# A change to a kernel

A Trainium2 kernel in raw Bass. Each change is traced through the code before it is run; then its result is given, and at the end why.

## The inputs

From the reference program:

~~~python
kernel_name = 'mk_adj_ffn_d4_adj_r2_86b6fa'
~~~

The reference program's inputs, by name, type and shape:

~~~text
x: float32 [1354, 256]
adj: float32 [1354, 1354]
L0_gnn_W: float32 [256, 256]
L0_gnn_b: float32 [256]
L0_ffn_Wg: float32 [256, 8]
L0_ffn_W1: float32 [8, 256, 512]
L0_ffn_b1: float32 [8, 512]
L0_ffn_W2: float32 [8, 512, 256]
L0_ffn_b2: float32 [8, 256]
L1_ffn_gate_w: float32 [8, 256]
L1_ffn_gate_b: float32 [8]
L1_ffn_sw1: float32 [2, 1024, 256]
L1_ffn_sb1: float32 [2, 1024]
L1_ffn_sw2: float32 [2, 256, 1024]
L1_ffn_sb2: float32 [2, 256]
L1_ffn_rw1: float32 [8, 1024, 256]
L1_ffn_rb1: float32 [8, 1024]
L1_ffn_rw2: float32 [8, 256, 1024]
L1_ffn_rb2: float32 [8, 256]
L2_gnn_W_node: float32 [256, 256]
L2_gnn_b_node: float32 [256]
L2_gnn_K: float32 [4, 256, 256]
L2_gnn_A_self: float32 [4, 256]
L2_gnn_A_neigh: float32 [4, 256]
L2_ffn_in_proj_w: float32 [1024, 256]
L2_ffn_conv_w: float32 [512, 1, 4]
L2_ffn_conv_b: float32 [512]
L2_ffn_x_proj_w: float32 [48, 512]
L2_ffn_dt_proj_w: float32 [512, 16]
L2_ffn_dt_proj_b: float32 [512]
L2_ffn_A_log: float32 [512, 16]
L2_ffn_D_skip: float32 [512]
L2_ffn_out_proj_w: float32 [256, 512]
L2_ffn_moe_w1: float32 [2, 512, 256]
L2_ffn_moe_b1: float32 [2, 512]
L2_ffn_moe_w2: float32 [2, 256, 512]
L2_ffn_moe_b2: float32 [2, 256]
L3_gnn_W_sa: float32 [256, 256]
L3_gnn_a_sa: float32 [1, 512]
L3_gnn_W_gcnb: float32 [256, 256]
L3_gnn_b_gcnb: float32 [256]
L3_gnn_Wa: float32 [1, 512]
L3_gnn_ba: float32 [1]
L3_gnn_Wb: float32 [1, 512]
L3_gnn_bb: float32 [1]
L3_ffn_Wr: float32 [256, 8]
L3_ffn_W1: float32 [8, 256, 1024]
L3_ffn_b1: float32 [8, 1024]
L3_ffn_W2: float32 [8, 1024, 256]
L3_ffn_b2: float32 [8, 256]
~~~

## The kernel

This version passes the check below. Parts that the changes do not touch are left out, as marked.

~~~python
from contextlib import ExitStack
# ... lines 2 to 7 stand in the diff
P = 128
N = 1354
D = 256
KD = D // P
NT = -(-N // P)
LAST = N - (NT - 1) * P
CW = 512
NC = -(-N // CW)
TPC = CW // P
XC = D + 4
# ... lines 18 to 26 left out
H_BANKS, Y_BANKS = 4, 2
CHUNK_W = [min(CW, N - c * CW) for c in range(NC)]
CHUNK_T = [range(c * TPC, min((c + 1) * TPC, NT)) for c in range(NC)]
def rows(t):
    return P if t < NT - 1 else LAST
FFN = {"f0": (8, 4), "f1": (10, 8), "f2": (2, 4), "f3": (8, 8)}
T_ITEMS = KD * NC
# ... lines 34 to 50 left out
H0, Y0 = {}, {}
_h = _y = 0
for _name, _nh, _ny in STAGES:
    H0[_name], Y0[_name] = _h, _y
# ... lines 55 to 60 stand in the diff
def build(nc, a, out):
    ctx = ExitStack()
# ... lines 63 to 82 stand in the diff
        bias0 = sb("bias0", [P, D])
        bias3 = sb("bias3", [P, D])
# ... lines 85 to 92 left out
        malog = sb("malog", [P, DB * DS])
        mA = sb("mA", [P, DB * DS])
# ... lines 95 to 100 stand in the diff
        gmx = sb("gmx", [P, NT])
        gsum = sb("gsum", [P, NT])
# ... lines 103 to 112 left out
        tmp = sb("tmp", [P, 2, D])
        xT3 = xT[:, :].rearrange("p (k n) -> p k n", k=KD)
# ... lines 115 to 136 stand in the diff
                        for i in range(3)]
        o += 3 * DB * MW
# ... lines 139 to 152 left out
        psH = [ctx.enter_context(nc.psum_tensor(f"psH{i}", [P, 512], F32)) for i in range(H_BANKS)]
        psY = [ctx.enter_context(nc.psum_tensor(f"psY{i}", [P, 512], F32)) for i in range(Y_BANKS)]
        psM = [ctx.enter_context(nc.psum_tensor(f"psM{i}", [P, 512], F32)) for i in range(2)]
        psB, psC = psY, psM
        x_in = sem("x_in")
        adj_in = [sem(f"adj_in{j}") for j in range(NT)]
        const_in = sem("const_in")
# ... lines 160 to 166 stand in the diff
        y_used = sem("y_used")
        chain = sem("chain")
# ... lines 169 to 174 left out
        b_added = sem("b_added")
# ... lines 176 to 204 left out
        block = ctx.enter_context(nc.Block())
        @block.sync
        def _(sp):
# ... lines 208 to 232 stand in the diff
            load_rest("f1")
            load_first("f2", "f1")
            load_first("f3", "f2")
            load_rest("f3")
            sp.wait_ge(y_used, Y_BANKS + Y_END)
            sp.dma_start(out[0:(NT - 1) * P, :].rearrange("(t p) d -> p t d", p=P), x[:, 0:NT - 1, :]).then_inc(out_done, DMA)
            sp.dma_start(out[(NT - 1) * P:N, :], x[0:LAST, NT - 1, :]).then_inc(out_done, DMA)
            sp.wait_ge(out_done, 2 * DMA)
        @block.gpsimd
        def _(pool):
            n_const = 0
            for dst, key in ((ident[:, :], "ident"), (ones[:, :], "ones"), (before[:, :], "before"), (wgate[:, :, :, :], "wgate"),
                             (bnode[:, :], "bnode"), (mcw[:, :, :], "mcw"), (mcb[:, :], "mcb"), (mdb[:, :], "mdb"),
                             (mds[:, :], "mds"), (malog[:, :], "malog")):
                pool.dma_start(dst, a[key]).then_inc(const_in, DMA)
                n_const += 1
            for dst, key, w in ((bias0[:, :], "bias0", D), (bias3[:, :], "bias3", D), (bgate[:, :], "bgate", 8), (bab[:, :], "bab", 2)):
                pool.dma_start(dst, a[key].broadcast_to([P, w])).then_inc(const_in, DMA)
                n_const += 1
            assert n_const == N_CONST
            pool.dma_start(g0w, a["g0w"]).then_inc(gw_in, DMA)
            pool.wait_ge(part_done, 1)
            pool.wait_ge(y_used, Y_BANKS + Y0["f0"])
# ... lines 256 to 270 stand in the diff
            pe.sem_inc(y_done, 1)
            pe.wait_ge(const_in, DMA * N_CONST)
            def transposes(src, stage, ln):
                pe.wait_ge(ln_out, LN[ln] + 1)
                i = H0[stage]
                for k in range(KD):
                    for c in range(NC):
                        pe.wait_ge(h_used, i + 1)
# ... lines 279 to 281 left out
                        last.then_inc(h_done, 1)
                        i += 1
                pe.wait_ge(h_used, H_BANKS + i)
            def gate_logits(stage):
                g = GATE[stage]
                for t in range(NT):
                    for k in range(KD):
                        last = nc.tensor.matmul(psM[0][:, t * 8:(t + 1) * 8], xT3[:, k, t * P:(t + 1) * P],
                                                wgate[:, g, k, :], start=(k == 0), stop=(k == KD - 1))
# ... lines 291 to 335 stand in the diff
                    for j in range(NT):
                        last = nc.tensor.matmul(psY[y % Y_BANKS][0:rows(t), 0:cols],
                                                src[0:rows(j), j, t * P - off:t * P - off + rows(t)],
                                                values[0:rows(j), j, 0:cols], start=(j == 0), stop=(j == NT - 1))
                    last.then_inc(y_done, 1)
                    y += 1
                return y
            def project(y, src3, w3, blocks, cols):
                for t in range(NT):
                    pe.wait_ge(y_used, y + 1)
# ... lines 346 to 348 left out
                    last.then_inc(y_done, 1)
# ... lines 350 to 353 left out
            for c in range(NC):
                pe.wait_ge(h_used, i + 1)
                for j in range(NT):
                    pe.wait_ge(adj_in[j], DMA)
                    last = nc.tensor.matmul(psH[i % H_BANKS][:, 0:CHUNK_W[c]], ones[:, :],
                                            adj3[:, j, c * CW:c * CW + CHUNK_W[c]], start=(j == 0), stop=(j == NT - 1))
                last.then_inc(h_done, 1)
                i += 1
            pe.wait_ge(gw_in, DMA)
# ... lines 363 to 370 left out
            for c in range(NC):
                pe.wait_ge(blk, c + 1)
                y = attend(y, CHUNK_T[c], block3[c % 2], c * CW, xn, D + 1)
            transposes(xn, "t_f1", "f1")
# ... lines 375 to 381 stand in the diff
                    pe.wait_ge(h_used, i + 1)
                    for k in range(KD):
                        last = nc.tensor.matmul(psH[i % H_BANKS][:, 0:CHUNK_W[c]], g2n[:, k, k2 * P:(k2 + 1) * P],
                                                xT3[:, k, c * CW:c * CW + CHUNK_W[c]], start=(k == 0), stop=(k == KD - 1))
                    last.then_inc(h_done, 1)
                    i += 1
            pe.wait_ge(h_used, H_BANKS + i)
# ... lines 389 to 395 left out
            pe.wait_ge(mw_in, 4 * DMA)
            i = H0["mamba_in"] + T_ITEMS
            for d in range(DB):
                for c in range(NC):
                    pe.wait_ge(h_used, i + 1)
# ... lines 401 to 414 left out
            with pe.Fori(0, NC) as c:
# ... lines 416 to 431 left out
                pe.wait_ge(h_used, c * (2 * DB) + (H_BANKS + i))
# ... lines 433 to 448 left out
            pe.wait_ge(m_y, NC + 1)
            project(Y0["mamba_out"], xs, mwo, DB, D)
            transposes(xh, "t_f2", "f2")
            ffn("f2")
            transposes(xn, "g3", "g3")
            pe.wait_ge(gw_in, 8 * DMA)
            for k2 in range(KD):
                for k in range(KD):
                    last = nc.tensor.matmul(psM[0][:, 2 * k2:2 * k2 + 2], g3t[:, k, k2 * P:(k2 + 1) * P], g3a[:, k, :],
                                            start=(k == 0), stop=(k == KD - 1))
            last.then_inc(a_done, 1)
# ... lines 460 to 462 left out
            for c in range(NC):
                pe.wait_ge(h_used, i + 1)
# ... lines 465 to 467 left out
                last.then_inc(h_done, 1)
# ... lines 469 to 471 left out
            pe.wait_ge(adj_again, DMA)
# ... lines 473 to 480 left out
        def _(act):
            act.sem_inc(h_used, H_BANKS)
            n_own = [0]
            def own(ins):
                n_own[0] += 1
                ins.then_inc(act_chain, 1)
                act.wait_ge(act_chain, n_own[0])
            def ln_root(ln):
                act.wait_ge(ln_var, LN[ln] + 1)
                nc.scalar.activation(std[:, :], var[:, :], ACT.Sqrt).then_inc(ln_std, 1)
# ... lines 491 to 542 stand in the diff
            take_transposes("g2")
            i = H0["g2"] + T_ITEMS
# ... lines 545 to 558 left out
            def silu_of(d):
                act.wait_ge(conv_done, d + 1)
                nc.scalar.activation(xs[:, d, :], cacc[d % 2], ACT.Silu, bias=mcb[:, d:d + 1]).then_inc(xs_ready, 1)
# ... lines 562 to 576 left out
            with act.Fori(0, NC) as c:
                i = H0["mamba_scan"]
                act.wait_ge(m_y, c + 1)
                nc.scalar.activation(dbcc[:, :], dbc[:, bass.ds(c * MW, MW)], ACT.Copy).then_inc(m_dbc, 1)
                for d in range(DB):
                    act.wait_ge(h_done, c * (2 * DB) + (i + d + 1))
                    nc.scalar.activation(delta[:, d, :], psH[(i + d) % H_BANKS][:, 0:MW], ACT.Abs, bias=mdb[:, d:d + 1])\
                        .then_inc(act_chain, 1)
                    nc.scalar.activation(u[:, d, :], psH[(i + d) % H_BANKS][:, 0:MW], ACT.Relu, bias=mdb[:, d:d + 1])\
                        .then_inc(h_used, 1)
                act.wait_ge(act_chain, c * DB + (n_own[0] + DB))
                nc.scalar.activation(delta[:, :, :], delta[:, :, :], ACT.Exp, scale=-1.0).then_inc(sp_ready, 1)
                for d in range(DB):
                    act.wait_ge(h_done, c * (2 * DB) + (i + DB + d + 1))
                    nc.scalar.activation(zg[:, d, :], psH[(i + DB + d) % H_BANKS][:, 0:MW], ACT.Silu).then_inc(h_used, 1)
                act.wait_ge(m_chain, c * M_CHAIN + (len(LOG1P) + 1))
                for n in range(DS):
                    act.wait_ge(m_hc, c * DS + (n + 1))
                    for d in range(DB):
# ... lines 596 to 603 stand in the diff
            for c in range(NC):
                take(H0["g3"] + T_ITEMS + c, row[:, c * CW:c * CW + CHUNK_W[c]], CHUNK_W[c])
            for c in range(NC):
                act.wait_ge(blk_raw, NC + c + 1)
                b = block3[c % 2][:, :, 0:CHUNK_W[c]]
                nc.scalar.activation(b, b, ACT.Exp, scale=-1.0).then_inc(blk_exp, 1)
# ... lines 610 to 625 stand in the diff
            tt, ts, stt = nc.vector.tensor_tensor, nc.vector.tensor_scalar, nc.vector.scalar_tensor_tensor
            def own(ins):
                n_own[0] += 1
                ins.then_inc(chain, 1)
                dve.wait_ge(chain, n_own[0])
            def layernorm(src, dst, ln):
# ... lines 632 to 637 left out
                ts(var[:, :], mv[:, :, 1], EPS, None, ALU.add).then_inc(ln_var, 1)
                dve.wait_ge(ln_std, LN[ln] + 1)
                own(nc.vector.reciprocal(rstd[:, :], std[:, :]))
                for t in range(NT):
# ... lines 642 to 652 stand in the diff
                def per_token(v):
                    return v[:, :].unsqueeze(2).broadcast_to([P, NT, 8])
                if biased:
                    own(tt(lg[:, :, :], logits, wide(bgate[:, :], NT, 8), ALU.add))
                else:
                    own(nc.vector.tensor_copy(lg[:, :, :], logits))
                own(nc.vector.tensor_reduce(gmx[:, :], lg[:, :, :], AX_X, ALU.max))
                tt(lg[:, :, :], lg[:, :, :], per_token(gmx), ALU.subtract).then_inc(g_shift, 1)
                dve.wait_ge(g_exp, g + 1)
                own(nc.vector.tensor_reduce(gsum[:, :], pr[:, :, :], AX_X, ALU.add))
                own(nc.vector.reciprocal(gsum[:, :], gsum[:, :]))
                own(tt(pr[:, :, :], pr[:, :, :], per_token(gsum), ALU.mult))
                c0, c1 = (v.rearrange("p (t e f) -> p t e f", e=8, f=8) for v in cmp)
                pf = pr[:, :, :].unsqueeze(2).broadcast_to([P, NT, 8, 8])
                pe_ = pr[:, :, :].unsqueeze(3).broadcast_to([P, NT, 8, 8])
                tt(c0, pf, pe_, ALU.is_gt)
                own(tt(c1, pf, pe_, ALU.is_equal))
                c1f = cmp[1].rearrange("p (t e) -> p t e", e=64)
                own(tt(c1f, c1f, wide(before[:, :], NT, 64), ALU.mult))
                own(tt(cmp[0], cmp[0], cmp[1], ALU.add))
                own(nc.vector.tensor_reduce(rank[:, :, :], c0, AX_X, ALU.add))
                own(stt(gates[:, :, 0:8], rank[:, :, :], 2.0, pr[:, :, :], ALU.is_lt, ALU.mult))
                if renorm:
# ... lines 676 to 708 stand in the diff
            dve.wait_ge(const_in, DMA * N_CONST)
            dve.wait_ge(adj_in[0], DMA)
            ts(cnt, adj3[:, 0, :], 0.0, None, ALU.is_gt)
            own(nc.vector.tensor_copy(mxp, adj3[:, 0, :]))
            for j in range(1, NT):
                dve.wait_ge(adj_in[j], DMA)
# ... lines 715 to 720 stand in the diff
                r = rows(t)
                own(tt(dscr[0:r, 0:r], rsum[0:r, t * P:t * P + r], ident[0:r, 0:r], ALU.mult))
                own(nc.vector.tensor_reduce(deg[0:r, t:t + 1], dscr[0:r, 0:r], AX_X, ALU.add))
            ts(dinv[:, :], deg[:, :], 1e-35, None, ALU.max).then_inc(deg_max, 1)
# ... lines 725 to 728 left out
            for t in range(NT):
                dve.wait_ge(y_done, y + 2)
                ts(V3[0:rows(t), t, 0:D], psY[y % Y_BANKS][0:rows(t), 0:D], dinv[0:rows(t), t:t + 1], None, ALU.mult).then_inc(y_used, 1)
                y += 1
            dve.wait_ge(y_used, Y_BANKS + y)
            dve.sem_inc(v_ready, 1)
            for t in range(NT):
                r = rows(t)
                dve.wait_ge(y_done, y + 2)
                stt(tmp[0:r, t % 2, :], psY[y % Y_BANKS][0:r, 0:D], dinv[0:r, t:t + 1], bias0[0:r, :], ALU.mult, ALU.add).then_inc(y_used, 1)
                y += 1
                dve.wait_ge(y_used, Y_BANKS + y)
# ... lines 741 to 750 stand in the diff
            own(nc.vector.reciprocal(nB, nB))
            def block1(c):
# ... lines 753 to 755 left out
                tt(b, b, av, ALU.add).then_inc(blk, 1)
            def take1(c):
                for t in CHUNK_T[c]:
                    r, y = rows(t), Y0["g1"] + t
                    dve.wait_ge(y_done, y + 2)
                    own(nc.vector.reciprocal(rc[0:r, 0, 0:1], psY[y % Y_BANKS][0:r, D:D + 1]))
                    stt(x[0:r, t, :], psY[y % Y_BANKS][0:r, 0:D], rc[0:r, 0, 0:1], x[0:r, t, :], ALU.mult, ALU.add).then_inc(y_used, 1)
                    dve.wait_ge(y_used, Y_BANKS + y + 1)
            block1(0)
            block1(1)
# ... lines 766 to 774 stand in the diff
            dve.wait_ge(gw_in, 3 * DMA)
            own(tt(g2k[:, 0], g2k[:, 0], g2k[:, 1], ALU.add))
            own(tt(g2k[:, 0], g2k[:, 0], g2k[:, 2], ALU.add))
            own(tt(g2k[:, 0], g2k[:, 0], g2k[:, 3], ALU.add))
            ts(g2k[:, 0], g2k[:, 0], 0.25, None, ALU.mult).then_inc(kmean, 1)
            own(ts(row[:, 0:N], row[:, 0:N], -1.0, 1.0, ALU.mult, ALU.add))
            own(ts(row[:, 0:N], row[:, 0:N], NEG, None, ALU.mult))
            def block2(c):
                b, w = block3[c % 2][:, :, 0:CHUNK_W[c]], CHUNK_W[c]
                own(ts(b, adj3[:, :, c * CW:c * CW + w], -1.0, 1.0, ALU.mult, ALU.add))
                stt(b, b, NEG, wide(row[:, c * CW:c * CW + w], NT, w), ALU.mult, ALU.subtract).then_inc(blk_raw, 1)
            def take2(c):
                for t in CHUNK_T[c]:
                    r, y = rows(t), Y0["g2"] + NT + t
                    dve.wait_ge(y_done, y + 2)
                    own(nc.vector.reciprocal(rc[0:r, 0, 0:1], psY[y % Y_BANKS][0:r, D:D + 1]))
                    ts(tmp[0:r, 0, :], psY[y % Y_BANKS][0:r, 0:D], rc[0:r, 0, 0:1], 0.0, ALU.mult, ALU.max).then_inc(y_used, 1)
                    dve.wait_ge(y_used, Y_BANKS + y + 1)
# ... lines 793 to 796 left out
            for t in range(NT):
                dve.wait_ge(y_done, y + 2)
# ... lines 799 to 825 left out
            with dve.Fori(0, NC) as c:
# ... lines 827 to 837 left out
                for n in range(DS):
# ... lines 839 to 848 left out
                    tt(hC[n % 2], hS, wide(psC[n % 2][:, 0:MW], DB, MW), ALU.mult).then_inc(m_hc, 1)
                dve.wait_ge(m_acc, c * DS + DS)
                for d in range(DB):
                    last = stt(dBx[:, d, :], xs[:, d, bass.ds(c * MW, MW)], mds[:, d:d + 1],
                               psH[(H0["mamba_scan"] + d) % H_BANKS][:, 0:MW], ALU.mult, ALU.add)
# ... lines 854 to 859 stand in the diff
                tt(xh[0:r, t, :], psY[y % Y_BANKS][0:r, 0:D], xh[0:r, t, :], ALU.add).then_inc(y_used, 1)
            all_taken("f2")
# ... lines 862 to 870 stand in the diff
            for t in range(NT):
                dve.wait_ge(y_done, y + 2)
                nc.vector.tensor_copy(V3[0:rows(t), t, 0:D + 2], psY[y % Y_BANKS][0:rows(t), 0:D + 2]).then_inc(y_used, 1)
                y += 1
            for t in range(NT):
                r = rows(t)
                dve.wait_ge(y_done, y + 2)
                nc.vector.tensor_copy(xn[0:r, t, 0:D], psY[y % Y_BANKS][0:r, 0:D])
                nc.vector.tensor_copy(xn[0:r, t, D + 1:XC], psY[y % Y_BANKS][0:r, D + 1:XC]).then_inc(y_used, 1)
                y += 1
            dve.wait_ge(y_used, Y_BANKS + y)
            dve.sem_inc(v_ready, 1)
            dve.wait_ge(h_used, H_BANKS + H0["g3"] + T_ITEMS + NC)
            dve.wait_ge(adj_again, DMA)
            def block3_(c):
                b, w = block3[c % 2][:, :, 0:CHUNK_W[c]], CHUNK_W[c]
                own(tt(b, wide(row[:, c * CW:c * CW + w], NT, w), xn[:, :, D + 1:D + 2].broadcast_to([P, NT, w]), ALU.add))
                stt(b, b, 0.01, b, ALU.mult, ALU.max).then_inc(blk_raw, 1)
# ... lines 889 to 899 left out
            def take_a(c):
                for t in CHUNK_T[c]:
                    r, y = rows(t), ya + NT + t
                    dve.wait_ge(y_done, y + 2)
# ... lines 904 to 907 left out
                    stt(XB[0:r, t, :], psY[y % Y_BANKS][0:r, 0:D], rc[0:r, t % 2, 0:1], XB[0:r, t, :], ALU.mult, ALU.add).then_inc(y_used, 1)
# ... lines 909 to 914 left out
            dve.wait_ge(y_used, Y_BANKS + ya + NT)
            own(tt(sig[:, :, :], sig[:, :, :], wide(bab[:, :], NT, 2), ALU.add))
            dve.sem_inc(za_ready, 1)
            mask3(1)
            dve.wait_ge(za_sig, 1)
            take_a(0)
# ... lines 921 to 926 stand in the diff
            dve.wait_ge(fin_sig, 1)
# ... lines 928 to 934 stand in the diff
         -0.13674769705756462, 0.07836166802050314, -0.02958850739350184, 0.005253457797072649)
M_CHAIN = len(LOG1P) + 2 + 2 * DS + 1
def kernel(**inputs):
# ... lines 938 to 944 left out
    def experts(w):
# ... lines 946 to 954 left out
    g3sa = i["L3_gnn_W_sa"]
# ... lines 956 to 959 left out
        "before": np.tile(np.tril(np.ones((8, 8), f), -1).reshape(1, 64), (P, 1)),
# ... lines 961 to 993 left out
~~~

## The check

Each version is built for the chip and then run in the instruction-level simulator with its race detector on. The run must end, and the outputs must be finite and agree with the reference within bounds. A version can fail by a data race, a semaphore race, a deadlock, NaN or inf, wrong values, a read of memory that it has not written, or a refusal by the build. The simulator fills memory that was never written with NaN and refuses most reads of bytes that still belong to an earlier tile. The race detector takes semaphore waits and drains, with what follows from them, as order. Queue order serves between TensorE's matmuls and transposes, except in the row-tile case below; on another engine it does not order a compute instruction's write after an earlier compute instruction's read, whatever the distance. It also counts as data races, when nothing orders them, two engines on one PSUM bank and 32-partition quadrant, reads included; two matmuls from different row tiles of one tiling mode into one bank and quadrant; and two Pool instructions in which different Q7 cores both read or both write the same 16 partitions, the cores being counted from each operand's start partition. A wait on an engine's compute instruction covers its earlier compute instructions. Most reads of SBUF or PSUM bytes last written under another tensor's name are refused, padding included.

## Change 1, to the kernel above

~~~diff
--- before.py
+++ after.py
@@ -2,6 +2,7 @@
 import concourse.bass as bass
 from concourse import mybir
 F32 = mybir.dt.float32
+F16 = mybir.dt.float16
 ALU = mybir.AluOpType
 ACT = mybir.ActivationFunctionType
 AX_X = mybir.AxisListType.X
@@ -55,6 +56,15 @@
     _h, _y = _h + _nh, _y + _ny
 Y_END = _y
 LOADS0 = {"f0": 0, "f1": 8, "f2": 18, "f3": 20}
+XS, WS, HS = 256.0, 256.0, 64.0
+PIECE = 1024
+PIECES = {k: 2 * fb * KD * P // PIECE for k, (_, fb) in FFN.items()}
+PIECE0, ITEM0 = {}, {}
+_p = _i = 0
+for _name, (_e, _fb) in FFN.items():
+    PIECE0[_name], ITEM0[_name] = _p, _i
+    _p, _i = _p + _e * PIECES[_name], _i + _e * NC * _fb
+X_SPLIT0 = {"f0": 0, "f1": 1, "f2": 2, "f3": 3}
 LN = {n: i for i, n in enumerate(["g0", "f0", "g1", "f1", "g2", "m_a", "m_b", "f2", "g3", "f3"])}
 GATE = {"f0": 0, "f1": 1, "f3": 2}
 DMA = 16
@@ -63,20 +73,22 @@
     with ctx:
         def sb(name, shape):
             return ctx.enter_context(nc.sbuf_tensor(name, shape, F32))
+        def sb16(name, shape):
+            return ctx.enter_context(nc.sbuf_tensor(name, shape, F16))
         def sem(name):
             return ctx.enter_context(nc.semaphore(name))
         x = sb("x", [P, NT, D])
         xn = sb("xn", [P, NT, XC])
         xT = sb("xT", [P, KD * NT * P])
         adjT = sb("adjT", [P, NT * N])
-        w1 = sb("w1", [P, 2, KD * 1024])
-        w2 = sb("w2", [P, 2, 8 * D])
+        wparts = sb16("wparts", [P, 2, 2, 2, 8 * D])
+        stage = sb("stage", [P, 2, PIECE])
         b1 = sb("b1", [P, 2, 8])
         b2 = sb("b2", [P, 2, D])
         work = sb("work", [P, 2 * NT * CW])
         V = sb("V", [P, NT * XC])
         row = sb("row", [P, MN])
-        gw = sb("gw", [P, 10 * D])
+        gw = sb("gw", [P, KD * D])
         ident = sb("ident", [P, P])
         ones = sb("ones", [P, P])
         before = sb("before", [P, 64])
@@ -95,6 +107,7 @@
         carry = sb("carry", [P, DB * DS])
         dbcc = sb("dbcc", [48, MW])
         gates = sb("gates", [P, NT, 10])
+        gates_s = sb("gates_s", [P, NT, 10])
         lg = sb("lg", [P, NT, 8])
         pr = sb("pr", [P, NT, 8])
         rank = sb("rank", [P, NT, 8])
@@ -115,22 +128,26 @@
         adj3 = adjT[:, :].rearrange("p (j n) -> p j n", j=NT)
         V3 = V[:, :].rearrange("p (j n) -> p j n", j=NT)
         block3 = [work[:, h * NT * CW:(h + 1) * NT * CW].rearrange("p (j n) -> p j n", j=NT) for h in range(2)]
-        hT = [work[:, h * 8 * CW:(h + 1) * 8 * CW].rearrange("p (f n) -> p f n", f=8) for h in range(2)]
+        hT = {fb: [[work[:, h * fb * CW:(h + 1) * fb * CW].bitcast(F16)[:, q * fb * CW:(q + 1) * fb * CW]
+                    .rearrange("p (f n) -> p f n", f=fb) for q in range(2)] for h in range(2)] for fb in (4, 8)}
+        x16 = [work[:, 8192:8192 + KD * NT * P].bitcast(F16)[:, q * KD * NT * P:(q + 1) * KD * NT * P]
+               .rearrange("p (k n) -> p k n", k=KD) for q in range(2)]
+        hraw = xn[:, :, :].rearrange("p t n -> p (t n)")[:, 0:4 * CW].rearrange("p (r n) -> p r n", r=4)
         cnt = work[:, 4096:4096 + N]
-        hT4 = [work[:, h * 4 * CW:(h + 1) * 4 * CW].rearrange("p (f n) -> p f n", f=4) for h in range(2)]
         mxp = work[:, 4096 + N:4096 + 2 * N]
         rsum = work[:, 4096 + 2 * N:4096 + 3 * N]
-        cmp = [work[:, 8192 + 704 * i:8192 + 704 * (i + 1)] for i in range(2)]
+        cmp = [V[:, N + 704 * i:N + 704 * (i + 1)] for i in range(2)]
         nB = V[:, 0:N]
         dscr = tmp[:, 0, 0:P]
         g0w = gw[:, 0:KD * D].rearrange("p (k n) -> p k n", k=KD)
         g2n = gw[:, 0:KD * D].rearrange("p (k n) -> p k n", k=KD)
-        g2k = gw[:, KD * D:5 * KD * D].rearrange("p (h k n) -> p h k n", h=4, k=KD)
-        g3r = gw[:, 0:KD * XC].rearrange("p (k n) -> p k n", k=KD)
-        g3l = gw[:, 520:520 + KD * XC].rearrange("p (k n) -> p k n", k=KD)
-        g3t = gw[:, 1040:1040 + KD * D].rearrange("p (k n) -> p k n", k=KD)
-        g3a = gw[:, 1552:1552 + 4].rearrange("p (k n) -> p k n", k=KD)
-        uT3 = block3[1][:, 0:KD * 3, :].rearrange("p (k c) n -> p k (c n)", k=KD)
+        spare = block3[1].rearrange("p j n -> p (j n)")
+        g2k = spare[:, 3072:3072 + 4 * KD * D].rearrange("p (h k n) -> p h k n", h=4, k=KD)
+        g3r = spare[:, 0:KD * XC].rearrange("p (k n) -> p k n", k=KD)
+        g3l = spare[:, 520:520 + KD * XC].rearrange("p (k n) -> p k n", k=KD)
+        g3t = spare[:, 1040:1040 + KD * D].rearrange("p (k n) -> p k n", k=KD)
+        g3a = spare[:, 1552:1552 + 4].rearrange("p (k n) -> p k n", k=KD)
+        uT3 = spare[:, 0:3072].rearrange("p (k n) -> p k n", k=KD)
         xs = adjT[:, 0:DB * MN].rearrange("p (d n) -> p d n", d=DB)
         o = DB * MN
         delta, u, zg = [adjT[:, o + i * DB * MW:o + (i + 1) * DB * MW].rearrange("p (d n) -> p d n", d=DB)
@@ -160,7 +177,14 @@
         gw_in = sem("gw_in")
         mw_in = sem("mw_in")
         adj_again = sem("adj_again")
-        w_in = [sem(f"w_in{s}") for s in range(2)]
+        b_in = [sem(f"b_in{s}") for s in range(2)]
+        st_in = [sem(f"st_in{s}") for s in range(2)]
+        w_hi = sem("w_hi")
+        w_split = sem("w_split")
+        x_hi = sem("x_hi")
+        x_split = sem("x_split")
+        h_hi = sem("h_hi")
+        h_split = sem("h_split")
         h_done = sem("h_done")
         h_used = sem("h_used")
         y_done = sem("y_done")
@@ -208,25 +232,28 @@
             sp.dma_start(x[:, :, :], a["x"]).then_inc(x_in, DMA)
             for j in range(NT):
                 sp.dma_start(adj3[:, j, :], a["adj"][:, j, :]).then_inc(adj_in[j], DMA)
-            def load_expert(stage, e, slot):
-                _, fb = FFN[stage]
-                k = stage[1]
-                sp.dma_start(w1[:, slot, 0:KD * fb * P], a[f"w1_{k}"][bass.ds(e, 1)].rearrange("a p f -> (a p) f")).then_inc(w_in[slot], DMA)
-                sp.dma_start(w2[:, slot, 0:fb * D], a[f"w2_{k}"][bass.ds(e, 1)].rearrange("a p f -> (a p) f")).then_inc(w_in[slot], DMA)
-                sp.dma_start(b1[:, slot, 0:fb], a[f"b1_{k}"][bass.ds(e, 1)].rearrange("a p f -> (a p) f")).then_inc(w_in[slot], DMA)
-                sp.dma_start(b2[:, slot, :], a[f"b2_{k}"][bass.ds(e, 1)].broadcast_to([P, D])).then_inc(w_in[slot], DMA)
-            def load_first(stage, before_stage):
+            def load_expert(stage_, e, slot, q):
+                k, n = stage_[1], PIECES[stage_]
+                fb = FFN[stage_][1]
+                sp.dma_start(b1[:, slot, 0:fb], a[f"b1_{k}"][bass.ds(e, 1)].rearrange("a p f -> (a p) f")).then_inc(b_in[slot], DMA)
+                sp.dma_start(b2[:, slot, :], a[f"b2_{k}"][bass.ds(e, 1)].broadcast_to([P, D])).then_inc(b_in[slot], DMA)
+                for i in range(n):
+                    w = a[f"w{1 + i // (n // 2)}_{k}"][bass.ds(e, 1)].rearrange("a p f -> (a p) f")
+                    o_ = i % (n // 2) * PIECE
+                    sp.wait_ge(w_split, q + (i + 1))
+                    sp.dma_start(stage[:, i % 2, :], w[:, o_:o_ + PIECE]).then_inc(st_in[i % 2], DMA)
+            def load_first(stage_, before_stage):
                 for s in range(2):
                     if before_stage:
                         n = FFN[before_stage][0]
                         sp.wait_ge(y_used, Y_BANKS + Y0[before_stage] + NT * (n - 1 + s))
-                    load_expert(stage, s, s)
-            def load_rest(stage):
-                n = FFN[stage][0]
+                    load_expert(stage_, s, s, PIECE0[stage_] + s * PIECES[stage_])
+            def load_rest(stage_):
+                n = FFN[stage_][0]
                 with sp.Fori(1, n // 2) as pair:
                     for s in range(2):
-                        sp.wait_ge(y_used, pair * 2 * NT + (Y_BANKS + Y0[stage] + NT * (s - 1)))
-                        load_expert(stage, pair * 2 + s, s)
+                        sp.wait_ge(y_used, pair * 2 * NT + (Y_BANKS + Y0[stage_] + NT * (s - 1)))
+                        load_expert(stage_, pair * 2 + s, s, pair * (2 * PIECES[stage_]) + (PIECE0[stage_] + s * PIECES[stage_]))
             load_first("f0", None)
             load_rest("f0")
             load_first("f1", "f0")
@@ -256,15 +283,17 @@
             pool.partition_all_reduce(nB, cnt, P, bass.bass_isa.ReduceOp.add).then_inc(all_done, 1)
             pool.partition_all_reduce(row[:, 0:N], mxp, P, bass.bass_isa.ReduceOp.max).then_inc(all_done, 1)
             pool.dma_start(g2n, a["g2n"]).then_inc(gw_in, DMA)
+            pool.wait_ge(y_used, Y_BANKS + Y0["g2"])
             pool.dma_start(g2k, a["g2k"]).then_inc(gw_in, DMA)
             pool.wait_ge(blk_exp, NC)
             for dst, key in ((mwin, "mwin"), (mwx, "mwx"), (mwdt, "mwdt"), (mwo, "mwo")):
                 pool.dma_start(dst, a[key]).then_inc(mw_in, DMA)
-            for dst, key in ((g3r[:, :, 0:D], "g3sa"), (g3r[:, :, D + 2:D + 4], "g3x"), (g3l[:, :, 0:D + 2], "g3l"),
-                             (g3t, "g3t"), (g3a, "g3a")):
-                pool.dma_start(dst, a[key]).then_inc(gw_in, DMA)
             pool.wait_ge(y_used, Y_BANKS + Y0["f2"])
             pool.dma_start(adjT[:, :], a["adj"].rearrange("p j n -> p (j n)")).then_inc(adj_again, DMA)
+            pool.wait_ge(y_used, Y_BANKS + Y0["g3"])
+            for dst, key in ((g3t, "g3t"), (g3a, "g3a"), (g3l[:, :, 0:D + 2], "g3l"), (g3r[:, :, 0:D], "g3sa"),
+                             (g3r[:, :, D + 2:D + 4], "g3x")):
+                pool.dma_start(dst, a[key]).then_inc(gw_in, DMA)
             pool.wait_ge(adj_again, DMA)
         @block.tensor
         def _(pe):
@@ -291,45 +320,46 @@
                 last.then_inc(g_done, 1)
             def ffn(stage):
                 experts, fb = FFN[stage]
-                hbuf = hT4 if fb == 4 else hT
-                h0, y0 = H0[stage], Y0[stage]
-                per_h, per_y = 2 * NC * fb, 2 * NT
+                h0, y0, i0 = H0[stage], Y0[stage], ITEM0[stage]
+                per_h, per_y, per_w = 2 * NC * fb, 2 * NT, 2 * PIECES[stage]
+                parts = ((0, 0), (0, 1), (1, 0))
+                pe.wait_ge(x_split, X_SPLIT0[stage] + 1)
                 def body(pair):
                     def hidden(s, c):
-                        w = w1[:, s, 0:KD * fb * P].rearrange("p (k f) -> p k f", k=KD)
                         for f in range(fb):
                             i = (s * NC + c) * fb + f
                             pe.wait_ge(h_used, pair * per_h + (h0 + i + 1))
                             for k in range(KD):
-                                last = nc.tensor.matmul(psH[(h0 + i) % H_BANKS][:, 0:CHUNK_W[c]],
-                                                        w[:, k, f * P:(f + 1) * P],
-                                                        xT3[:, k, c * CW:c * CW + CHUNK_W[c]],
-                                                        start=(k == 0), stop=(k == KD - 1))
+                                for wq, xq in parts:
+                                    last = nc.tensor.matmul(psH[(h0 + i) % H_BANKS][:, 0:CHUNK_W[c]],
+                                                            wparts[:, s, 0, wq, (k * fb + f) * P:(k * fb + f + 1) * P],
+                                                            x16[xq][:, k, c * CW:c * CW + CHUNK_W[c]],
+                                                            start=(k == wq == xq == 0), stop=(k == KD - 1 and wq == 1))
                             last.then_inc(h_done, 1)
                     def output(s, c):
-                        w = w2[:, s, 0:fb * D].rearrange("p (f n) -> p f n", f=fb)
-                        pe.wait_ge(h_used, pair * per_h + (H_BANKS + h0 + (s * NC + c + 1) * fb))
+                        pe.wait_ge(h_split, pair * (per_h // 2) + (2 + (i0 + (s * NC + c + 1) * fb) // 2))
                         for n, t in enumerate(CHUNK_T[c]):
                             i = s * NT + t
                             pe.wait_ge(y_used, pair * per_y + (y0 + i + 1))
                             for f in range(fb):
-                                last = nc.tensor.matmul(psY[(y0 + i) % Y_BANKS][0:rows(t), 0:D],
-                                                        hbuf[(s * NC + c) % 2][:, f, n * P:n * P + rows(t)],
-                                                        w[:, f, :], start=(f == 0), stop=(f == fb - 1))
+                                for hq, wq in parts:
+                                    last = nc.tensor.matmul(psY[(y0 + i) % Y_BANKS][0:rows(t), 0:D],
+                                                            hT[fb][(s * NC + c) % 2][hq][:, f, n * P:n * P + rows(t)],
+                                                            wparts[:, s, 1, wq, f * D:(f + 1) * D],
+                                                            start=(f == hq == wq == 0), stop=(f == fb - 1 and hq == 1))
                             last.then_inc(y_done, 1)
                     order = [(s, c) for s in range(2) for c in range(NC)]
                     for n, (s, c) in enumerate(order):
                         if c == 0:
-                            pe.wait_ge(w_in[s], pair * (4 * DMA) + 4 * DMA * (LOADS0[stage] // 2 + 1))
+                            pe.wait_ge(w_split, pair * per_w + (2 + PIECE0[stage] + (s + 1) * PIECES[stage]))
                         hidden(s, c)
                         if n:
                             output(*order[n - 1])
                     output(*order[-1])
-                if experts == 2:
-                    body(0)
-                else:
-                    with pe.Fori(0, experts // 2) as pair:
+                if experts > 2:
+                    with pe.Fori(0, experts // 2 - 1) as pair:
                         body(pair)
+                body(experts // 2 - 1)
             def attend(y, tiles, src, off, values, cols):
                 for t in tiles:
                     pe.wait_ge(y_used, y + 1)
@@ -375,7 +405,7 @@
             gate_logits("f1")
             ffn("f1")
             transposes(xn, "g2", "g2")
-            pe.wait_ge(gw_in, 3 * DMA)
+            pe.wait_ge(gw_in, 2 * DMA)
             i = H0["g2"] + T_ITEMS
             for k2 in range(KD):
                 for c in range(NC):
@@ -491,52 +521,69 @@
             def take(i, dst, width, func=ACT.Copy, rows_=P, **kw):
                 act.wait_ge(h_done, i + 1)
                 nc.scalar.activation(dst, psH[i % H_BANKS][0:rows_, 0:width], func, **kw).then_inc(h_used, 1)
-            def take_transposes(stage):
+            def take_transposes(stage, split=False):
                 i = H0[stage]
                 for k in range(KD):
                     for c in range(NC):
                         w = len(CHUNK_T[c]) * P
+                        if split:
+                            act.wait_ge(h_done, i + 1)
+                            last = nc.scalar.activation(x16[0][:, k, c * CW:c * CW + w], psH[i % H_BANKS][:, 0:w], ACT.Copy, scale=XS)
+                            last.then_inc(x_hi, 1)
                         take(i, xT3[:, k, c * CW:c * CW + w], w)
                         i += 1
+            def weights_hi(stage_, pair, e, i):
+                n = PIECES[stage_]
+                q = PIECE0[stage_] + e * n + i
+                act.wait_ge(st_in[i % 2], pair * (n * DMA) + (q // 2 + 1) * DMA)
+                dst = wparts[:, e % 2, i // (n // 2), 0, i % (n // 2) * PIECE:(i % (n // 2) + 1) * PIECE]
+                nc.scalar.activation(dst, stage[:, i % 2, :], ACT.Copy, scale=WS).then_inc(w_hi, 1)
+            def first_weights_hi(stage_, half):
+                for i in range(2 * half, min(2 * half + 2, PIECES[stage_])):
+                    weights_hi(stage_, 0, 0, i)
             def gate_exp(stage, scale):
                 act.wait_ge(g_shift, GATE[stage] + 1)
                 nc.scalar.activation(pr[:, :, :], lg[:, :, :], ACT.Exp, scale=scale).then_inc(g_exp, 1)
-            def ffn(stage, func):
-                experts, fb = FFN[stage]
-                hbuf = hT4 if fb == 4 else hT
-                h0, y0 = H0[stage], Y0[stage]
-                def body(pair):
-                    tiles = 0
+            def ffn(stage_, func):
+                experts, fb = FFN[stage_]
+                h0, i0 = H0[stage_], ITEM0[stage_]
+                def body(pair, last_pair):
                     for s in range(2):
-                        act.wait_ge(w_in[s], pair * (4 * DMA) + 4 * DMA * (LOADS0[stage] // 2 + 1))
+                        act.wait_ge(b_in[s], pair * (2 * DMA) + 2 * DMA * (LOADS0[stage_] // 2 + 1))
                         for c in range(NC):
-                            act.wait_ge(y_done, pair * (2 * NT) + (1 + y0 + tiles - len(CHUNK_T[(c - 1) % NC])))
-                            tiles += len(CHUNK_T[c])
                             for f in range(fb):
-                                i = h0 + (s * NC + c) * fb + f
-                                act.wait_ge(h_done, pair * (2 * NC * fb) + (i + 1))
-                                nc.scalar.activation(hbuf[(s * NC + c) % 2][:, f, 0:CHUNK_W[c]], psH[i % H_BANKS][:, 0:CHUNK_W[c]],
-                                                     func, bias=b1[:, s, f:f + 1]).then_inc(h_used, 1)
-                if experts == 2:
-                    body(0)
-                else:
-                    with act.Fori(0, experts // 2) as pair:
-                        body(pair)
+                                i = (s * NC + c) * fb + f
+                                if f % 2 == 0:
+                                    act.wait_ge(h_split, pair * (NC * fb) + ((i0 + i) // 2 + 1))
+                                act.wait_ge(h_done, pair * (2 * NC * fb) + (h0 + i + 1))
+                                nc.scalar.activation(hraw[:, (i0 + i) % 4, 0:CHUNK_W[c]], psH[(h0 + i) % H_BANKS][:, 0:CHUNK_W[c]],
+                                                     func, bias=b1[:, s, f:f + 1], scale=1.0 / (XS * WS)).then_inc(h_used, 1)
+                            if c == 1 and not (s == 1 and last_pair):
+                                for i in range(PIECES[stage_]):
+                                    weights_hi(stage_, pair, s + 1, i)
+                if experts > 2:
+                    with act.Fori(0, experts // 2 - 1) as pair:
+                        body(pair, False)
+                body(experts // 2 - 1, True)
             ln_root("g0")
             take_transposes("g0")
             for c in range(NC):
                 take(H0["g0"] + T_ITEMS + c, rsum[:, c * CW:c * CW + CHUNK_W[c]], CHUNK_W[c])
+            first_weights_hi("f0", 0)
             act.wait_ge(deg_max, 1)
             nc.scalar.activation(dsq[:, :], dinv[:, :], ACT.Sqrt).then_inc(deg_root, 1)
             ln_root("f0")
-            take_transposes("t_f0")
+            first_weights_hi("f0", 1)
+            take_transposes("t_f0", split=True)
             gate_exp("f0", 1.0)
             ffn("f0", ACT.Gelu_apprx_tanh)
             act.wait_ge(all_done, 1)
             nc.scalar.activation(nB, nB, ACT.Sqrt).then_inc(cnt_root, 1)
             ln_root("g1")
+            first_weights_hi("f1", 0)
             ln_root("f1")
-            take_transposes("t_f1")
+            first_weights_hi("f1", 1)
+            take_transposes("t_f1", split=True)
             gate_exp("f1", 1.0)
             ffn("f1", ACT.Gelu)
             ln_root("g2")
@@ -596,8 +643,10 @@
                         last = nc.scalar.activation(dA[n % 2][:, d, :], delta[:, d, :], ACT.Exp, scale=mA3[:, n, d:d + 1])
                     last.then_inc(m_dA, 1)
             n_own[0] += NC * DB
+            first_weights_hi("f2", 0)
             ln_root("f2")
-            take_transposes("t_f2")
+            first_weights_hi("f2", 1)
+            take_transposes("t_f2", split=True)
             ffn("f2", ACT.Relu)
             ln_root("g3")
             take_transposes("g3")
@@ -610,16 +659,20 @@
                 if c == 1:
                     act.wait_ge(za_ready, 1)
                     nc.scalar.activation(sig[:, :, :], sig[:, :, :], ACT.Sigmoid).then_inc(za_sig, 1)
+            first_weights_hi("f3", 0)
             act.wait_ge(fin_ready, 1)
             nc.scalar.activation(XB[:, 0:NT - 1, :], XB[:, 0:NT - 1, :], ACT.Sigmoid)
             nc.scalar.activation(XB[0:LAST, NT - 1, :], XB[0:LAST, NT - 1, :], ACT.Sigmoid).then_inc(fin_sig, 1)
             ln_root("f3")
-            take_transposes("t_f3")
+            first_weights_hi("f3", 1)
+            take_transposes("t_f3", split=True)
             gate_exp("f3", 1.0 / 2.5)
             ffn("f3", ACT.Gelu_apprx_tanh)
         @block.vector
         def _(dve):
             dve.sem_inc(y_used, Y_BANKS)
+            dve.sem_inc(w_split, 2)
+            dve.sem_inc(h_split, 2)
             dve.sem_inc(m_y, 1)
             dve.sem_inc(m_hc, 2)
             n_own = [0]
@@ -642,11 +695,23 @@
                     last = ts(dst[:, t, 0:D], src[:, t, 0:D], mv[:, t, 0:1], rstd[:, t:t + 1], ALU.subtract, ALU.mult)
                 last.then_inc(ln_out, 1)
                 dve.wait_ge(ln_out, LN[ln] + 1)
+            def weights_lo(stage_, pair, e, i):
+                n = PIECES[stage_]
+                dve.wait_ge(w_hi, pair * (2 * n) + (PIECE0[stage_] + e * n + i + 1))
+                hi, lo = (wparts[:, e % 2, i // (n // 2), q, i % (n // 2) * PIECE:(i % (n // 2) + 1) * PIECE] for q in range(2))
+                stt(lo, stage[:, i % 2, :], WS, hi, ALU.mult, ALU.subtract).then_inc(w_split, 1)
+            def first_weights_lo(stage_, half):
+                for i in range(2 * half, min(2 * half + 2, PIECES[stage_])):
+                    weights_lo(stage_, 0, 0, i)
+            def split_x(stage_):
+                dve.wait_ge(x_hi, T_ITEMS * (X_SPLIT0[stage_] + 1))
+                dve.wait_ge(h_used, H_BANKS + H0["t_" + stage_] + T_ITEMS)
+                stt(x16[1], xT3, XS, x16[0], ALU.mult, ALU.subtract).then_inc(x_split, 1)
             def all_taken(stage):
                 dve.wait_ge(y_used, Y_BANKS + Y0[stage])
             def wide(ap, n, w):
                 return ap.unsqueeze(1).broadcast_to([P, n, w])
-            def gating(stage, biased, shared, renorm):
+            def gating(stage, biased, renorm):
                 g = GATE[stage]
                 dve.wait_ge(g_done, g + 1)
                 logits = psM[0][:, 0:NT * 8].rearrange("p (t e) -> p t e", e=8)
@@ -676,33 +741,51 @@
                     own(nc.vector.tensor_reduce(gsum[:, :], gates[:, :, 0:8], AX_X, ALU.add))
                     own(nc.vector.reciprocal(gsum[:, :], gsum[:, :]))
                     own(tt(gates[:, :, 0:8], gates[:, :, 0:8], per_token(gsum), ALU.mult))
-                if shared:
-                    own(nc.vector.memset(gates[:, :, 8:10], 1.0))
-            n_bias = {"f0": 0, "f1": 8, "f2": 18, "f3": 20}
-            def ffn(stage):
-                experts, _ = FFN[stage]
-                y0 = Y0[stage]
-                def body(pair):
-                    for s in range(2):
-                        def gate(t):
-                            e = s if isinstance(pair, int) else pair * 2 + s
-                            return gates[0:rows(t), t, bass.ds(e, 1)]
-                        dve.wait_ge(w_in[s], pair * (4 * DMA) + 4 * DMA * (LOADS0[stage] // 2 + 1))
+            def ffn(stage_):
+                experts, fb = FFN[stage_]
+                y0, h0, i0 = Y0[stage_], H0[stage_], ITEM0[stage_]
+                own(ts(gates_s[:, :, :], gates[:, :, :], 1.0 / (HS * WS), None, ALU.mult))
+                def body(pair, last_pair):
+                    def gate(g, s, t):
+                        return g[0:rows(t), t, bass.ds(pair * 2 + s, 1)]
+                    def split(s, c):
+                        w = CHUNK_W[c]
+                        for f in range(0, fb, 2):
+                            i = (s * NC + c) * fb + f
+                            raw = hraw[:, (i0 + i) % 4:(i0 + i) % 4 + 2, 0:w]
+                            hi, lo = (hT[fb][(s * NC + c) % 2][q][:, f:f + 2, 0:w] for q in range(2))
+                            dve.wait_ge(h_used, pair * (2 * NC * fb) + (H_BANKS + h0 + i + 2))
+                            ts(hi, raw, HS, None, ALU.mult).then_inc(h_hi, 1)
+                            dve.wait_ge(h_hi, pair * (NC * fb) + ((i0 + i) // 2 + 1))
+                            stt(lo, raw, HS, hi, ALU.mult, ALU.subtract).then_inc(h_split, 1)
+                    def add_bias(s):
+                        dve.wait_ge(b_in[s], pair * (2 * DMA) + 2 * DMA * (LOADS0[stage_] // 2 + 1))
                         dve.wait_ge(y_used, pair * (2 * NT) + (Y_BANKS + y0 + s * NT))
                         for t in range(NT):
-                            last = stt(x[0:rows(t), t, :], b2[0:rows(t), s, :], gate(t), x[0:rows(t), t, :], ALU.mult, ALU.add)
+                            last = stt(x[0:rows(t), t, :], b2[0:rows(t), s, :], gate(gates, s, t), x[0:rows(t), t, :], ALU.mult, ALU.add)
                         last.then_inc(b_added, 1)
-                        dve.wait_ge(b_added, pair * 2 + (n_bias[stage] + s + 1))
-                        for t in range(NT):
+                        dve.wait_ge(b_added, pair * 2 + (LOADS0[stage_] + s + 1))
+                    def add_output(s, c):
+                        if c == 0:
+                            add_bias(s)
+                        for n, t in enumerate(CHUNK_T[c]):
                             i = y0 + s * NT + t
                             dve.wait_ge(y_done, pair * (2 * NT) + (i + 2))
-                            stt(x[0:rows(t), t, :], psY[i % Y_BANKS][0:rows(t), 0:D], gate(t), x[0:rows(t), t, :],
+                            stt(x[0:rows(t), t, :], psY[i % Y_BANKS][0:rows(t), 0:D], gate(gates_s, s, t), x[0:rows(t), t, :],
                                 ALU.mult, ALU.add).then_inc(y_used, 1)
-                if experts == 2:
-                    body(0)
-                else:
-                    with dve.Fori(0, experts // 2) as pair:
-                        body(pair)
+                            if c == 0 and n < PIECES[stage_] and not (s == 1 and last_pair):
+                                weights_lo(stage_, pair, s + 1, n)
+                    order = [(s, c) for s in range(2) for c in range(NC)]
+                    for n, (s, c) in enumerate(order):
+                        split(s, c)
+                        if n:
+                            add_output(*order[n - 1])
+                    add_output(*order[-1])
+                if experts > 2:
+                    with dve.Fori(0, experts // 2 - 1) as pair:
+                        body(pair, False)
+                body(experts // 2 - 1, True)
+            nc.vector.memset(gates[:, :, :], 1.0)
             own(nc.vector.memset(xn[:, :, D:XC], 1.0))
             dve.wait_ge(x_in, DMA)
             layernorm(x, xn, "g0")
@@ -715,6 +798,7 @@
                 stt(cnt, adj3[:, j, :], 0.0, cnt, ALU.is_gt, ALU.add)
                 own(tt(mxp[0:rows(j), :], mxp[0:rows(j), :], adj3[0:rows(j), j, :], ALU.max))
             dve.sem_inc(part_done, 1)
+            first_weights_lo("f0", 0)
             own(nc.vector.memset(deg[:, :], 0.0))
             dve.wait_ge(h_used, H_BANKS + H0["g0"] + T_ITEMS + NC)
             for t in range(NT):
@@ -741,10 +825,13 @@
                 last = stt(x[0:r, t, :], tmp[0:r, t % 2, :], 0.0, x[0:r, t, :], ALU.max, ALU.add)
             own(last)
             layernorm(x, xn, "f0")
-            gating("f0", False, False, False)
+            first_weights_lo("f0", 1)
+            split_x("f0")
+            gating("f0", False, False)
             ffn("f0")
             all_taken("g1")
             layernorm(x, xn, "g1")
+            own(nc.vector.memset(xn[:, :, D:XC], 1.0))
             dve.wait_ge(all_done, 2)
             dve.wait_ge(cnt_root, 1)
             own(ts(nB, nB, 1e-12, None, ALU.max))
@@ -766,9 +853,12 @@
             take1(0)
             block1(2)
             take1(1)
+            first_weights_lo("f1", 0)
             take1(2)
             layernorm(x, xn, "f1")
-            gating("f1", True, True, False)
+            first_weights_lo("f1", 1)
+            split_x("f1")
+            gating("f1", True, False)
             ffn("f1")
             all_taken("g2")
             layernorm(x, xn, "g2")
@@ -854,6 +944,7 @@
                 mown(last)
                 tt(xs[:, :, bass.ds(c * MW, MW)], dBx, zg[:, :, :], ALU.mult).then_inc(m_y, 1)
                 assert m[0] == M_CHAIN
+            first_weights_lo("f2", 0)
             for t in range(NT):
                 r, y = rows(t), Y0["mamba_out"] + t
                 dve.wait_ge(y_done, y + 2)
@@ -862,9 +953,12 @@
             layernorm(xh, xh, "f2")
             own(nc.vector.memset(gates[:, :, 0:2], 0.5))
             own(tt(x[:, :, :], x[:, :, :], xn[:, :, 0:D], ALU.add))
+            first_weights_lo("f2", 1)
+            split_x("f2")
             ffn("f2")
             all_taken("g3")
             layernorm(x, xn, "g3")
+            own(nc.vector.memset(xn[:, :, D:XC], 1.0))
             dve.wait_ge(a_done, 1)
             nc.vector.tensor_copy(g3r[:, :, D:D + 2], psM[0][:, 0:4].rearrange("p (k n) -> p k n", k=KD)).then_inc(a_used, 1)
             y = Y0["g3"]
@@ -921,6 +1015,7 @@
             block3_(2)
             mask3(2)
             take_a(1)
+            first_weights_lo("f3", 0)
             take_a(2)
             dve.wait_ge(y_used, Y_BANKS + Y0["t_f3"])
             dve.sem_inc(fin_ready, 1)
@@ -928,7 +1023,9 @@
             tt(x[:, 0:NT - 1, :], x[:, 0:NT - 1, :], XB[:, 0:NT - 1, :], ALU.add)
             own(tt(x[0:LAST, NT - 1, :], x[0:LAST, NT - 1, :], XB[0:LAST, NT - 1, :], ALU.add))
             layernorm(x, xn, "f3")
-            gating("f3", False, False, True)
+            first_weights_lo("f3", 1)
+            split_x("f3")
+            gating("f3", False, True)
             ffn("f3")
 N_CONST = 14
 LOG1P = (1.0, -0.4999950151678741, 0.33319271342508366, -0.24844369892516138, 0.1911143108072622,
~~~

### Trace

1. Hunks in order.
 - F16, scales, PIECES/PIECE0/ITEM0 counts.
 - `w1`/`w2` become fp16 `wparts` plus `stage`; `gw` shrinks to KD*D; `gates_s` is new.
 - Views: `hT` fp16 in work, `x16` at work 8192, `hraw` in xn, `cmp` in V, and g2k and the g3 weights in `spare` (= block3[1]).
 - Semaphores: `b_in`, `st_in`, `w_hi`, `w_split`, `x_hi`, `x_split`, `h_hi`, `h_split`.
 - SP loads pieces of 1024. Pool gets a new wait before the g2k load, and the g3 loads move later.
 - PE runs three fp16 products per term; its g2 wait drops from 3*DMA to 2*DMA.
 - ACT makes hi parts and DVE makes lo parts. The last pair is peeled, and xn ones-columns are set again.

2. Sizes. `wparts` is 2*2*2*2048 fp16 = 32 KiB, as w1 and w2 were (16 + 16 KiB). `stage` adds 8192 B, `gw` gives back 2048*4 = 8192 B, and `gates_s` adds 440 B. Growth is small. `x16` ends at 8192 + 2816 = 11008 of 11264. `cmp` ends at 1354 + 1408 = 2762 of 2860. `hraw` takes 2048 of 2860. All fit.

3. Names: does the tensor `stage` clash with string parameters? `weights_hi(stage_, ...)` and `weights_lo` use `stage_` for the string. `gating(stage, ...)` and PE `ffn(stage)` shadow it but never index the tensor. No clash.

4. Weight pieces. PIECES is fb/2: 2 or 4. `sp.wait_ge(w_split, q + (i + 1))` with the initial 2 lets pieces 0 and 1 go at once; piece 2 needs 3, so piece 0 must be split. ACT waits `st_in[i % 2]` at (q//2+1)*16. The next DMA into that slot follows `w_split`, hence follows that wait, so each st_in semaphore has one DMA in flight. That agrees with the Trainium skill's DMA page, which asks for one semaphore per in-flight slot.

5. Does `weights_hi` for expert s+1 overwrite parts that PE still reads for s-1? It follows chunk c == 1 of expert s. PE order is hidden(s,0), output(s-1,2), hidden(s,1), and matmuls complete in order, so `h_done` for hidden(s,1) covers output(s-1,2). DVE's lo write follows `w_hi`. Closed.

6. `hraw` and `h_split`. For item g even, ACT needs g/2+1. With the initial 2, that means the split of items g-4, g-3 is done. For f0: g=0 needs 1, g=4 needs 3; a middle pair adds NC*fb = 12 and 24 items, a multiple of 4, so slots stay fixed. f1 starts at ITEM0 96 and needs 49, while f0 left 2+48 = 50. The lo instruction increments `h_split` after `h_hi` has been waited on, so both reads are done.

7. `hT` reuse. DVE order is split(0), split(1), add_output(0), split(2). split(n) follows add_output(n-2), whose `y_done` waits cover PE's reads. A pair has 6 chunks, so parity carries over. PE waits 2 + (i0+(s*NC+c+1)*fb)//2: for f0's first chunk 4, which is two splits. The peeled last pair uses the same formulas with pair = experts//2 - 1. No cycle shows.

8. `x16`. ACT writes hi (`x_hi`, 6 per stage). DVE waits on 6*(n+1) and also on `h_used` for the fp32 copy, then writes lo; PE waits `x_split`. During f0, `cnt` and `mxp` sit at 4096..6804; `hT[4]` stops at 4096 and `x16` begins at 8192, so the Pool reductions are undisturbed.

9. `hraw` over xn: is the ones column of xn lost? It is rewritten after layernorm g1 and g3, before the attends that use it (behind `blk` and later waits). For g2, the copy into V3 stands in left-out lines; no verdict rests on it.

10. Gates. The initial `memset(gates, 1.0)` is covered by the next `own`. Columns 8:10 stay 1.0 through f1, and `gates_s` is rescaled at each ffn start. The scale 1/(HS*WS) matches h*64 and w*256, and ACT's 1/(XS*WS) matches the hidden sums. The flags `start=(k == wq == xq == 0)` and stop at (1,0) bound each sum properly.

11. g3 loads. They go into spare after `y_used` reaches Y0["g3"], past f2's last matmul. PE waits 8*DMA, the total of all eight gw_in DMAs. Closed.

12. g2 loads. Pool issues
 `pool.dma_start(g2n, a["g2n"]).then_inc(gw_in, DMA)`
 `pool.wait_ge(y_used, Y_BANKS + Y0["g2"])`
 `pool.dma_start(g2k, a["g2k"]).then_inc(gw_in, DMA)`.
 The bytes of g2k are work 8704..10752, over `x16`; the y_used wait covers f1's reads. The space is safe.

13. What counts reach `gw_in`? g0w gives 16. PE waits DMA for it in g0, before f0, and Pool issues g2n only after `y_used` reaches f0, so that wait is clean. Then g2n adds 16 and g2k adds 16. PE now does `pe.wait_ge(gw_in, 2 * DMA)` after `transposes(xn, "g2", "g2")`. Is g2n known complete when g2k is issued? Pool's only wait between them is on `y_used`, raised by DVE through f0, g1 and f1. PE's waits in that span are h_used, y_used, blk, x_split, h_split and w_split; none descends from g2n's completion, and no printed line waits `gw_in` at 2*DMA earlier.

14. So g2n and g2k may both be in flight on one semaphore, and 32 can be g0w's 16 plus increments from either. Does the shared Pool queue order them? The Trainium skill's DMA page says two DMAs through one engine or queue are not ordered in completion, and that two in-flight DMAs sharing a semaphore let the early increments of the later one fill the earlier one's count. Nor does PE's wait precede g2k's issue: g2k needs only the y_used value, which also opens layernorm g2, while PE must first do the g2 transposes. g2k can therefore increment before the wait.

15. In the former code the wait was 3*DMA with three DMAs issued, so it was a total and unambiguous. DVE's `gw_in, 3 * DMA` is still a total, as the g3 loads follow `blk_exp`. Only the 2*DMA wait is partial.

16. Weighing. By timing g2n lands long before f1 ends, so the values would be right; but the order is not established by any semaphore, and the detector judges by waits. The consequent unordered read of g2n by PE is the same fault seen as data; the ambiguous wait itself comes first. Every other new handoff closed on a printed line. The forecast is a semaphore race at `pe.wait_ge(gw_in, 2 * DMA)`, with the remaining doubt being whether the detector treats one queue's DMAs as ordered.

Verdict before the run: it fails with a semaphore race (chance of passing: 27 in 100).

### Result

The version failed with a semaphore race.

~~~text
SemaphoreRace: PE (I-3968) waits for semaphore $113 gw_in >= 32, which can be met by Pool (I-402) (incremented it to 32) and also by Pool (I-404) (incremented it to 48): on hardware the wait may pass after either.
~~~

## Trying a fix

Steps 13 to 15 found this fault: PE's I-3968 waits `gw_in >= 32`, which Pool's I-402 (g2n, to 32) or I-404 (g2k, to 48) can meet. Ordering g2k's issue after g2n's completion cures it and keeps PE's earlier start; restoring `3 * DMA` would lose that.

~~~diff
--- before.py
+++ after.py
@@ -285,4 +285,5 @@
             pool.dma_start(g2n, a["g2n"]).then_inc(gw_in, DMA)
             pool.wait_ge(y_used, Y_BANKS + Y0["g2"])
+            pool.wait_ge(gw_in, 2 * DMA)
             pool.dma_start(g2k, a["g2k"]).then_inc(gw_in, DMA)
             pool.wait_ge(blk_exp, NC)
~~~

At Pool's new wait only g0w and g2n have been issued, so 32 is their total. The increments of g2k then follow those that PE's wait counts, which makes that wait safe. DVE's `3 * DMA` and PE's `8 * DMA` remain totals. The new wait cannot deadlock, because both counted DMAs precede it. The remaining risk is a second fault in mamba, g3 or the reused views, where left-out lines matter. Chance of passing: 82 in 100.

The patched version passed the check.

The run confirms that with `pool.wait_ge(gw_in, 2 * DMA)` in place the check finds no fault; the patched version was not run on a chip. The patch cures the fault, since g2k's increments now follow the ones that PE counts. It gives up having both loads in flight together and keeps PE's `2 * DMA`. The same wait could stand directly before `pool.wait_ge(y_used, Y_BANKS + Y0["g2"])`.

## Why change 1 failed

The deciding rule is on the Trainium skill's DMA page: DMAs on one queue are not ordered in completion, and of two in flight on one semaphore the later can fill the earlier's count. The earlier kernel was protected by `3 * DMA`, the sum of everything issued by then.

On a chip PE could read g2n before it has landed, by that page; a wrong result is possible though unlikely in timing (not run).

The trace in hindsight. The forecast was right. Steps 13 and 14 decided it.

Step 6 is false at "a middle pair adds NC*fb = 12 and 24 items". A pair adds 2*NC*fb = 24 and 48 items; 12 and 24 are its `h_split` increments. Both are multiples of 4, so the slot conclusion stands. Step 5's PE order holds for s = 1 only: for s = 0 the earlier pair's `output(*order[-1])` comes before `hidden(0,0)`, and `h_done` covers it all the same.

Step 1 is too broad at "ACT makes hi parts and DVE makes lo parts": that holds for the weights and x, but DVE makes both parts of h, as `ts(hi, raw, HS, None, ALU.mult)` shows. Step 13's list of PE's waits leaves out `ln_out`, which `transposes(xn, "t_f1", "f1")` waits on; DVE raises it in `layernorm`, before its first printed `gw_in` wait, so the conclusion stands.

Step 9 left g2's copy into V3 open because those lines are not printed; the patched version shows no failure there. Step 16 is therefore too broad at "Every other new handoff closed on a printed line". Step 16's claim that g2n lands long before f1 ends is a timing guess.

The result settles step 16's doubt: at this wait the detector does not take the `gw_in` increments of g2n and g2k, two DMAs on Pool's queue, as ordered. The trace named no second fault, and the patched version showed none.

To carry over. When a change lowers a wait on a semaphore shared by several DMAs to a partial sum, check that every DMA that the sum leaves out is issued only after the wait, or only after the counted DMAs are complete; otherwise order it so, wait for the total, or give each load its own semaphore.
